# A change to a kernel

A Trainium2 kernel in Tile for eight cores. Each change is traced through the code before it is run; then its result is given, and at the end why.

## The inputs

From the reference program:

~~~python
kernel_name = 'mk_decoder_preln_d1_seqx_r8_6a9439'
~~~

The reference program's inputs, by name, type and shape, before any split over the cores:

~~~text
x: bfloat16 [4, 256, 128]
ctx_1024: bfloat16 [4, 64, 128]
L0_attn_w_qkv: bfloat16 [128, 384]
L0_attn_ln_w: bfloat16 [128]
L0_attn_w_proj: bfloat16 [128, 128]
L0_xattn_ln_gamma: bfloat16 [128]
L0_xattn_ln_beta: bfloat16 [128]
L0_xattn_w_q: bfloat16 [128, 1024]
L0_xattn_w_kv: bfloat16 [128, 2048]
L0_xattn_w_out: bfloat16 [1024, 128]
L0_xattn_b_out: bfloat16 [128]
L0_xattn_gate: bfloat16 [1]
L0_ffn_router_w: bfloat16 [16, 128]
L0_ffn_bias: bfloat16 [16]
L0_ffn_gate_w: bfloat16 [16, 128, 128]
L0_ffn_up_w: bfloat16 [16, 128, 128]
L0_ffn_down_w: bfloat16 [16, 128, 128]
L0_ffn_sh_gate_w: bfloat16 [128, 256]
L0_ffn_sh_up_w: bfloat16 [128, 256]
L0_ffn_sh_down_w: bfloat16 [256, 128]
~~~

## The kernel

This version passes the check below.

~~~python
import ml_dtypes
import numpy as np
import concourse.bass as bass
import concourse.tile as tile
from concourse import mybir
DP = ("core_a", "core_b", "hbm")
F32 = mybir.dt.float32
F32R = mybir.dt.float32r
F16 = mybir.dt.float16
BF = mybir.dt.bfloat16
I32 = mybir.dt.int32
ALU = mybir.AluOpType
ACT = mybir.ActivationFunctionType
AX = mybir.AxisListType
def input_shard_spec():
    return {
        "x": (("core_a", "core_b"), "hbm", None),
        "ctx_1024": (("core_a", "core_b"), None, None),
    }
def _consts():
    p = np.arange(128)
    mask_t = np.where((p[:, None] % 32) > np.arange(32)[None, :], -1e30, 0.0)
    mask_s = np.where(np.arange(32)[None, :] > (p[:, None] % 32), -1e30, 0.0)
    ones_bd = (p[:, None] // 32 == (np.arange(128)[None, :] // 8) % 4).astype(np.float64)
    blk2 = (p[:, None] // 64 == np.arange(2)[None, :]).astype(np.float64)
    c = np.concatenate([mask_t, mask_s, ones_bd, blk2], axis=1)
    return np.ascontiguousarray(c.astype(ml_dtypes.bfloat16))
def kernel(tc: tile.TileContext, ins: dict, outs: list) -> None:
    nc = tc.nc
    sp = nc.sync
    P = 128
    cst = nc.inline_tensor(_consts(), name="kconsts")
    low = nc.inline_tensor(
        np.ascontiguousarray(np.broadcast_to(np.r_[-2.0 - np.arange(16) * 2.0**-19, 3e38], (128, 17)).astype(np.float32)), name="klow"
    )
    with tc.sbuf_pool(name="sb", bufs=1) as sb, tc.psum_pool(name="ps", bufs=1) as ps:
        def st(shape, dt, name):
            return sb.tile(list(shape), dt, name=name)
        def bank(i, shape, dt, name):
            return ps.tile(list(shape), dt, name=name, tag="b%d" % i)
        mine = st([P, 128], BF, "mine")
        every = st([P, 8, 128], BF, "every")
        ET = mybir.EngineType
        with tc.manual_schedule(engines={ET.PE, ET.DVE, ET.Activation, ET.Pool, ET.SP}):
            _body(tc, nc, ins, st, bank, cst, low, mine)
        with tc.collective(replica_groups=[list(range(8))], shared_outs=[every[:]], sems=1) as cc:
            (recv,) = cc.sems
            cc.remote_dma_broadcast_einops(every[:], mine[:], remote_sem=recv, repeat="R (q i) f -> S (R q) i f", sizes={"i": 8})
            cc.wait_inc(recv, 16, acquire=[every[:]])
        sp.dma_start(
            out=outs[0][:, :, :].flatten_outer_dims().rearrange("(p i) f -> p i f", i=8), in_=every[:]
        )
def _body(tc, nc, ins, st, bank, cst, low, mine):
    P = 128
    pe, act, dve, pool, sp = nc.tensor, nc.scalar, nc.vector, nc.gpsimd, nc.sync
    x_sb = st([P, 128], BF, "x_sb")
    wqkv = st([P, 384], BF, "wqkv")
    ctx = st([64, 128], BF, "ctx")
    cs_t = st([P, 194], BF, "cs_t")
    lnw = st([P, 128], BF, "lnw")
    wkv = st([P, 2048], BF, "wkv")
    wq2 = st([P, 1024], BF, "wq2")
    wp = st([P, 128], BF, "wp")
    wo2 = st([P, 8, 128], BF, "wo2")
    gb = st([P, 2], BF, "gb")
    gate = st([P, 1], BF, "gate")
    bo = st([1, 128], BF, "bo")
    rw = st([16, 128], BF, "rw")
    rbias = st([P, 16], BF, "rbias")
    masked = st([P, 17], F32, "masked")
    gw = st([P, 18, 128], BF, "gw")
    uw = st([P, 18, 128], BF, "uw")
    dw = st([P, 18, 128], BF, "dw")
    sp.dma_start(out=x_sb[:], in_=ins["x"][:, :, :].flatten_outer_dims())
    act.dma_start(out=wqkv[:], in_=ins["L0_attn_w_qkv"][:, :])
    sp.dma_start(out=ctx[:], in_=ins["ctx_1024"][:, :, :].flatten_outer_dims())
    act.dma_start(out=lnw[:], in_=ins["L0_attn_ln_w"][:].unsqueeze(0).broadcast_to([P, 128]))
    sp.dma_start(out=cs_t[:], in_=cst[:, :])
    sp.dma_start(out=wkv[:], in_=ins["L0_xattn_w_kv"][:, :])
    sp.dma_start(out=wq2[:], in_=ins["L0_xattn_w_q"][:, :])
    sp.dma_start(out=wp[:], in_=ins["L0_attn_w_proj"][:, :])
    sp.dma_start(out=wo2[:], in_=ins["L0_xattn_w_out"][:, :].rearrange("(j p) n -> p j n", p=128))
    sp.dma_start(out=gw[:, 16:18, :], in_=ins["L0_ffn_sh_gate_w"][:, :].rearrange("d (s f) -> d s f", s=2))
    sp.dma_start(out=uw[:, 16:18, :], in_=ins["L0_ffn_sh_up_w"][:, :].rearrange("d (s f) -> d s f", s=2))
    sp.dma_start(out=gw[:, 0:16, :], in_=ins["L0_ffn_gate_w"][:, :, :].rearrange("e d f -> d e f"))
    sp.dma_start(out=uw[:, 0:16, :], in_=ins["L0_ffn_up_w"][:, :, :].rearrange("e d f -> d e f"))
    sp.dma_start(out=dw[:, 16:18, :], in_=ins["L0_ffn_sh_down_w"][:, :].rearrange("(s f) d -> f s d", s=2))
    sp.dma_start(out=dw[:, 0:16, :], in_=ins["L0_ffn_down_w"][:, :, :].rearrange("e f d -> f e d"))
    ident_t = st([P, 128], BF, "ident")
    id16_t = st([P, 128], F16, "id16")
    onesf = st([P, 128], BF, "onesf")
    kh = st([P, 4, 136], F16, "kh")
    kl = st([P, 4, 136], F16, "kl")
    vh = st([P, 4, 136], F16, "vh")
    vl = st([P, 4, 136], F16, "vl")
    qh = st([P, 4, 160], F16, "qh")
    ql = st([P, 4, 160], F16, "ql")
    dve.memset(onesf[:], 1.0)
    pool.affine_select(
        out=ident_t[:], in_=onesf[:], pattern=[[-1, 128]], compare_op=ALU.is_equal, fill=0.0, base=0, channel_multiplier=1
    )
    pool.tensor_copy(id16_t[:], ident_t[:])
    ident, id16, ones = ident_t[:], id16_t[:], onesf[:]
    c5 = st([P, 4], F32, "c5")
    dve.memset(c5[:, 1:2], 1e-10)
    dve.memset(c5[:, 2:3], -0.5)
    for t in (kh, qh, kl, ql, vh, vl):
        dve.memset(t[:].rearrange("p a x -> p (a x)").bitcast(F32), 0.0)
    pool.dma_start(out=gb[:, 0:1], in_=ins["L0_xattn_ln_gamma"][:].unsqueeze(1))
    pool.dma_start(out=gb[:, 1:2], in_=ins["L0_xattn_ln_beta"][:].unsqueeze(1))
    pool.dma_start(out=gate[:], in_=ins["L0_xattn_gate"][:].unsqueeze(0).broadcast_to([P, 1]))
    w2 = st([P, 128], F32, "w2")
    pool.tensor_tensor(out=w2[:], in0=lnw[:], in1=lnw[:], op=ALU.mult)
    pool.dma_start(out=bo[:], in_=ins["L0_xattn_b_out"][:].unsqueeze(0))
    pool.dma_start(out=rw[:], in_=ins["L0_ffn_router_w"][:, :])
    pool.dma_start(out=rbias[:], in_=ins["L0_ffn_bias"][:].unsqueeze(0).broadcast_to([P, 16]))
    pool.dma_start(out=masked[:], in_=low[:, :])
    mask_t = cs_t[:, 0:32]
    mask_s = cs_t[:, 32:64]
    ones_bd = cs_t[:, 64:192]
    blk2 = cs_t[:, 192:194]
    act.preload_act_table_set("natural_log_exp_and_others")
    def kview(t):
        return t[:, :, 0:128].rearrange("p a (r e) -> p a r e", e=32)[:, :, :, 0:8]
    def qview(t):
        return t[:, :, 0:32]
    def kflat(t, a):
        return t[:].rearrange("p a x -> p (a x)")[:, a * 128:(a + 1) * 128]
    x1t = bank(5, [P, 128], F32, "x1")
    x1 = x1t[:]
    fill_rhs = ones.unsqueeze(1).broadcast_to([P, 2, 128])
    wcount = [0]
    def warm(n, b):
        t = bank(b, [P, 256], F32, "warm%d" % wcount[0])
        wcount[0] += 1
        for k in range(n):
            pe.matmul(t[:], ones, fill_rhs, start=True, stop=True)
    warm(8, 7)
    xT_ps = bank(0, [P, 128], BF, "xT_ps")
    pe.transpose(xT_ps[:], x_sb[:], ident)
    xT = st([P, 128], BF, "xT")
    dve.tensor_copy(xT[:], xT_ps[:])
    pe.matmul(x1, ident, x_sb[:], start=True, stop=False, skip_group_check=True)
    warm(1, 7)
    cs_ps = bank(2, [P, 384], F32, "cs_ps")
    csb = st([P, 384], F32, "csb")
    qkv = bank(1, [P, 384], F32, "qkv")
    sl = [slice(128, 256), slice(0, 128), slice(256, 384)]
    for i in range(2):
        pe.matmul(cs_ps[:, sl[i]], ones, wqkv[:, sl[i]], start=True, stop=True)
    for i in range(3):
        pe.matmul(qkv[:, sl[i]], xT[:], wqkv[:, sl[i]], start=True, stop=True)
    cs2_ps = bank(4, [P, 128], F32, "cs2_ps")
    pe.matmul(cs2_ps[:], ones, wqkv[:, sl[2]], start=True, stop=True)
    act.copy(csb[:, sl[0]], cs_ps[:, sl[0]])
    act.copy(csb[:, sl[1]], cs_ps[:, sl[1]])
    act.copy(csb[:, sl[2]], cs2_ps[:])
    cT_ps = bank(6, [P, 64], BF, "cT_ps")
    pe.transpose(cT_ps[:], ctx[:], ident[0:64, 0:64])
    cT = st([P, 64], BF, "cT")
    ST = bank(3, [P, 512], F32, "ST")
    pe.matmul(ST[:], ident, mask_t.unsqueeze(1).broadcast_to([P, 16, 32]), start=True, stop=False)
    warm(4, 7)
    stt = st([P, 6], F32, "stt")
    mv = st([P, 2], F32, "mv")
    nmu = st([P, 1], F32, "nmu")
    epsp = st([P, 1], F32, "epsp")
    qk = st([P, 2, 128], F32, "qk")
    ss = st([P, 3], F32, "ss")
    junk = st([P, 2, 128], F32, "junk")
    dve.bn_stats(stt[:], x_sb[:])
    dve.bn_aggr(mv[:], stt[:])
    dve.tensor_scalar(out=nmu[:], in0=mv[:, 0:1], scalar1=-1.0, scalar2=None, op0=ALU.mult)
    dve.tensor_scalar(out=epsp[:], in0=mv[:, 1:2], scalar1=1e-5, scalar2=1e-6, op0=ALU.add, op1=ALU.mult)
    dve.tensor_scalar(out=ss[:, 2:3], in0=mv[:, 1:2], scalar1=1e-5, scalar2=128.0 * (1.0 - 1e-6), op0=ALU.add, op1=ALU.mult)
    dve.scalar_tensor_tensor(out=qk[:, 1, :], in0=csb[:, 128:256], scalar=nmu[:], in1=qkv[:, 128:256], op0=ALU.mult, op1=ALU.add)
    act.activation(out=junk[:, 1, :], in_=qk[:, 1, :], func=ACT.Square, accum_out=ss[:, 1:2])
    dve.scalar_tensor_tensor(out=qk[:, 0, :], in0=csb[:, 0:128], scalar=nmu[:], in1=qkv[:, 0:128], op0=ALU.mult, op1=ALU.add)
    dve.scalar_tensor_tensor(
        out=junk[:, 0, :], in0=qk[:, 0, :], scalar=1.0, in1=qk[:, 0, :], op0=ALU.mult, op1=ALU.mult, accum_out=ss[:, 0:1]
    )
    lns = st([P, 3], F32, "lns")
    rqk = st([P, 3], F32, "rqk")
    act.activation(out=lns[:], in_=ss[:], func=ACT.Ln, bias=epsp[:], scale=1.0 / 128)
    act.activation(out=rqk[:], in_=lns[:], func=ACT.Exp, scale=-0.5)
    kw = st([P, 128], F32, "kw")
    vc = st([P, 128], F32, "vc")
    dve.scalar_tensor_tensor(out=kw[:], in0=qk[:, 1, :], scalar=float(8.0**-0.5), in1=w2[:], op0=ALU.mult, op1=ALU.mult)
    dve.scalar_tensor_tensor(out=vc[:], in0=csb[:, 256:384], scalar=nmu[:], in1=qkv[:, 256:384], op0=ALU.mult, op1=ALU.add)
    kr = "p (r a d) -> p a r d"
    qr = "p (r e) -> p r e"
    kw_v = kw[:].rearrange(kr, r=4, a=4)
    vc_v = vc[:].rearrange(kr, r=4, a=4)
    q_v = qk[:, 0, :].rearrange(qr, r=4)
    dve.tensor_scalar(out=kview(kh), in0=kw_v, scalar1=rqk[:, 1:2], scalar2=None, op0=ALU.mult)
    act.activation(out=qview(qh), in_=q_v, func=ACT.Copy, scale=rqk[:, 0:1])
    kn = st([P, 128], F32, "kn")
    qn = st([P, 128], F32, "qn")
    vn = st([P, 128], F32, "vn")
    act.activation(out=qn[:], in_=qk[:, 0, :], func=ACT.Copy, scale=rqk[:, 0:1])
    dve.tensor_scalar(out=kn[:], in0=kw[:], scalar1=rqk[:, 1:2], scalar2=None, op0=ALU.mult)
    dve.tensor_tensor(out=kview(kl), in0=kn[:].rearrange(kr, r=4, a=4), in1=kview(kh), op=ALU.subtract)
    pool.tensor_tensor(out=qview(ql), in0=qn[:].rearrange(qr, r=4), in1=qview(qh), op=ALU.subtract)
    act.activation(out=kview(vh), in_=vc_v, func=ACT.Copy, scale=rqk[:, 2:3])
    def gv(t):
        return t[:].rearrange("p g (a k) -> p a g k", k=32)
    def pv(t, o):
        return t[:, o:o + 4, :].rearrange("p a (g k) -> p a g k", k=32)
    S = bank(1, [P, 512], F32, "S")
    thk_ps = bank(0, [P, 4, 128], F16, "thk_ps")
    thq_ps = bank(4, [P, 4, 128], F16, "thq_ps")
    tlk_ps = bank(2, [P, 4, 128], F16, "tlk_ps")
    kTh = st([P, 4, 128], F16, "kTh")
    qTh = st([P, 4, 128], F16, "qTh")
    kTl = st([P, 4, 128], F16, "kTl")
    qTl = st([P, 4, 128], F16, "qTl")
    pe.matmul(S[:], ident, mask_s.unsqueeze(1).broadcast_to([P, 16, 32]), start=True, stop=False)
    warm(3, 7)
    for t, src in ((thk_ps, kh), (thq_ps, qh), (tlk_ps, kl)):
        for a in range(4):
            pe.transpose(t[:, a, :], kflat(src, a), id16)
    dve.tensor_copy(cT[:], cT_ps[:])
    vbh = st([P, 4, 128], F16, "vbh")
    vbl = st([P, 4, 128], F16, "vbl")
    def vb_mm(src, dst):
        for g in range(4):
            for a in range(4):
                pe.matmul(dst[32 * a:32 * a + 32, g, :], ident[:, 32 * g:32 * g + 32], kflat(src, a), start=True, stop=True)
    vbh_ps = bank(7, [P, 4, 128], F32, "vbh_ps")
    vb_mm(vh, vbh_ps)
    tlq_ps = bank(6, [P, 4, 128], F16, "tlq_ps")
    for a in range(4):
        pe.transpose(tlq_ps[:, a, :], kflat(ql, a), id16)
    dve.tensor_copy(gv(kTh), pv(thk_ps, 0))
    dve.tensor_copy(gv(qTh), pv(thq_ps, 0))
    dve.tensor_scalar(out=vn[:], in0=vc[:], scalar1=rqk[:, 2:3], scalar2=None, op0=ALU.mult)
    pool.tensor_tensor(out=kview(vl), in0=vn[:].rearrange(kr, r=4, a=4), in1=kview(vh), op=ALU.subtract)
    act.copy(gv(kTl), pv(tlk_ps, 0))
    act.copy(gv(qTl), pv(tlq_ps, 0))
    k2_ps = bank(0, [P, 8, 64], F32, "k2_ps")
    for g in range(4):
        pe.matmul(S[:, 128 * g:128 * g + 128], qTh[:, g, :], kTh[:, g, :], start=False, stop=(g == 3))
    for g in range(4):
        pe.matmul(ST[:, 128 * g:128 * g + 128], kTh[:, g, :], qTh[:, g, :], start=False, stop=False)
    for j in range(8):
        pe.matmul(k2_ps[:, j, :], wkv[:, 128 * j:128 * j + 128], cT[:], start=True, stop=True)
    for kt, qt in ((kTl, qTh),):
        for g in range(4):
            pe.matmul(ST[:, 128 * g:128 * g + 128], kt[:, g, :], qt[:, g, :], start=False, stop=False)
    for kt, qt in ((kTh, qTl),):
        for g in range(4):
            pe.matmul(ST[:, 128 * g:128 * g + 128], kt[:, g, :], qt[:, g, :], start=False, stop=False)
    tg = st([P, 2], F32, "tg")
    bt = st([1, 128], F32R, "bt")
    one1 = st([1, 128], F32R, "one1")
    pool.tensor_copy(one1[:], onesf[0:1, :])
    nm = st([P, 16], BF, "nm")
    dve.tensor_reduce(nm[:], S[:].rearrange("p (g k) -> p g k", k=32), axis=AX.X, op=ALU.max, negate=True)
    k2 = st([P, 8, 64], F16, "k2")
    v2 = st([P, 8, 64], F16, "v2")
    act.activation(out=tg[:, 0:1], in_=gate[:], func=ACT.Exp, scale=2.0)
    act.activation(out=k2[:], in_=k2_ps[:], func=ACT.Copy, scale=0.125)
    for g in range(4):
        for a in range(4):
            i = 4 * g + a
            pe.matmul(
                ST[32 * a:32 * a + 32, 128 * g:128 * g + 128],
                nm[:, i:i + 1].broadcast_to([P, 32]),
                ident,
                start=False,
                stop=(g == 3),
            )
    vbl_ps = bank(2, [P, 4, 128], F32, "vbl_ps")
    vb_mm(vl, vbl_ps)
    v2_ps = bank(6, [P, 8, 64], F32, "v2_ps")
    for j in range(8):
        pe.matmul(v2_ps[:, j, :], wkv[:, 1024 + 128 * j:1024 + 128 * j + 128], cT[:], start=True, stop=True)
    PT = st([P, 4, 128], F16, "PT")
    act.activation(out=PT[:].rearrange("p g c -> p (g c)"), in_=ST[:], func=ACT.Exp)
    wqT_ps = bank(1, [P, 4, 128], BF, "wqT_ps")
    wqT2_ps = bank(3, [P, 4, 128], BF, "wqT2_ps")
    for j in range(4):
        pe.transpose(wqT_ps[:, j, :], wq2[:, 128 * j:128 * j + 128], ident)
    wqT = st([P, 8, 128], BF, "wqT")
    dve.tensor_copy(vbh[:], vbh_ps[:])
    dve.tensor_copy(vbl[:], vbl_ps[:])
    dve.tensor_scalar(out=tg[:, 0:1], in0=tg[:, 0:1], scalar1=1.0, scalar2=None, op0=ALU.add)
    dve.tensor_copy(wqT[:, 0:4, :], wqT_ps[:])
    dve.reciprocal(tg[:, 1:2], tg[:, 0:1])
    dve.tensor_scalar(out=tg[:, 0:1], in0=tg[:, 1:2], scalar1=-2.0, scalar2=1.0, op0=ALU.mult, op1=ALU.add)
    L_ps = bank(0, [P, 128], F32, "L_ps")
    for r in range(4):
        pe.matmul(
            L_ps[32 * r:32 * r + 32, :], ones_bd[:, 32 * r:32 * r + 32], PT[:, :, 32 * r:32 * r + 32], start=True, stop=True
        )
    rL = st([P, 128], F32, "rL")
    lnL = st([P, 128], F32, "lnL")
    act.activation(out=lnL[:], in_=L_ps[:], func=ACT.Ln)
    act.activation(out=rL[:], in_=lnL[:], func=ACT.Exp, scale=-1.0)
    act.copy(v2[:], v2_ps[:])
    yT = bank(4, [P, 128], F32, "yT")
    for g in range(4):
        for vb, first in ((vbh, True), (vbl, False)):
            for r in range(4):
                o = yT[32 * r:32 * r + 32, 32 * g:32 * g + 32]
                pe.matmul(o, vb[:, g, 32 * r:32 * r + 32], PT[:, g, 32 * r:32 * r + 32], start=first, stop=not first)
    for j in range(4):
        pe.transpose(wqT2_ps[:, j, :], wq2[:, 512 + 128 * j:640 + 128 * j], ident)
    wpr = st([P, 128], F32R, "wpr")
    pool.tensor_copy(wpr[:], wp[:])
    gbf = st([P, 2], F32, "gbf")
    pool.tensor_copy(gbf[:], gb[:])
    gs = st([P, 8], F32, "gs")
    pool.memset(gs[:, 4:8], -3e38)
    th1 = st([P, 17], F32, "th1")
    pool.memset(th1[:, 16:17], 2e-20)
    bias2 = st([P, 4, 2, 4], F32, "bias2")
    bias2v = bias2[:].rearrange("p g d e -> p g (d e)")
    for d in range(2):
        pool.tensor_scalar(
            out=bias2[:, :, d, :], in0=rbias[:].rearrange("p (g e) -> p g e", e=4), scalar1=2.0, scalar2=1.0, op0=ALU.mult, op1=ALU.add
        )
    yn = st([P, 128], F32R, "yn")
    dve.tensor_tensor(out=yn[:], in0=yT[:], in1=rL[:], op=ALU.mult)
    dve.tensor_copy(wqT[:, 4:8, :], wqT2_ps[:])
    dve.tensor_scalar(out=bt[:], in0=bo[:], scalar1=tg[0:1, 0:1], scalar2=None, op0=ALU.mult)
    G = st([P, 2, 512], F16, "G")
    U = st([P, 2, 4, 128], F16, "U")
    gps = [bank(2, [P, 8, 64], F32, "gp0"), bank(0, [P, 8, 64], F32, "gp1")]
    for j in range(8):
        for par in range(2):
            pe.matmul(
                gps[par][:, j, :], wqT[64 * par:64 * par + 64, j, :], k2[64 * par:64 * par + 64, j, :], start=True, stop=True
            )
    pe.matmul(x1, yn[:], wpr[:], start=False, stop=True, skip_group_check=True)
    act.copy(G[:, 0, :], gps[0][:].rearrange("p j k -> p (j k)"))
    act.copy(G[:, 1, :], gps[1][:].rearrange("p j k -> p (j k)"))
    def layer_stats(src, tag):
        s6 = st([P, 6], F32, "s6" + tag)
        m2 = st([P, 2], F32, "m2" + tag)
        dve.bn_stats(s6[:], src)
        dve.bn_aggr(m2[:], s6[:])
        return m2
    ups = [bank(6, [P, 4, 128], F32, "up0"), bank(7, [P, 4, 128], F32, "up1")]
    for par in range(2):
        for j in range(8):
            h2 = j % 2
            pe.matmul(
                ups[par][64 * h2:64 * h2 + 64, j // 2, :],
                v2[64 * par:64 * par + 64, j, :],
                wo2[64 * par:64 * par + 64, j, :],
                start=True,
                stop=True,
            )
    rwT_ps = bank(3, [P, 16], BF, "rwT_ps")
    pe.transpose(rwT_ps[:], rw[:], ident[0:16, 0:16])
    warm(8, 4)
    mv2 = layer_stats(x1, "b")
    ln2 = st([P, 1], F32, "ln2")
    rstd2 = st([P, 1], F32, "rstd2")
    act.activation(out=ln2[:], in_=mv2[:, 1:2], func=ACT.Ln, bias=c5[:, 1:2], scale=1.0 + 1e-5)
    act.activation(out=rstd2[:], in_=ln2[:], func=ACT.Exp, scale=-0.5)
    rwT = st([P, 16], BF, "rwT")
    act.activation(out=rwT[:], in_=rwT_ps[:], func=ACT.Copy, scale=0.5)
    act.activation(out=U[:, 0, :, :], in_=ups[0][:], func=ACT.Copy, scale=tg[:, 0:1])
    act.activation(out=U[:, 1, :, :], in_=ups[1][:], func=ACT.Copy, scale=tg[:, 0:1])
    xn2 = st([P, 128], F16, "xn2")
    dve.tensor_scalar(out=xn2[:], in0=x1, scalar1=mv2[:, 0:1], scalar2=rstd2[:], op0=ALU.subtract, op1=ALU.mult)
    xn2_ps = bank(3, [P, 128], F16, "xn2_ps")
    pe.transpose(xn2_ps[:], xn2[:], id16)
    xnT = st([P, 128], F16, "xnT")
    warm(3, 4)
    dve.tensor_scalar(out=xnT[:], in0=xn2_ps[:], scalar1=gbf[:, 0:1], scalar2=gbf[:, 1:2], op0=ALU.mult, op1=ALU.add)
    S2 = [bank(1, [P, 512], F32, "S2a"), bank(4, [P, 512], F32, "S2b")]
    ST2 = [bank(2, [P, 4, 128], F32, "ST2a"), bank(0, [P, 4, 128], F32, "ST2b")]
    for par in range(2):
        pe.matmul(S2[par][:], xnT[:], G[:, par, :], start=True, stop=True)
    for par in range(2):
        for jj in range(4):
            pe.matmul(ST2[par][:, jj, :], G[:, par, 128 * jj:128 * jj + 128], xnT[:], start=(jj == 0), stop=False)
    nm2 = st([P, 2, 8], BF, "nm2")
    PT2 = st([P, 2, 4, 128], F16, "PT2")
    rl = st([P, 16], F16, "rl")
    PN = st([P, 2, 4, 128], F16, "PN")
    l_ps = [None, None]
    rlB = [None, None]
    for par in range(2):
        dve.tensor_reduce(nm2[:, par, :], S2[par][:].rearrange("p (h k) -> p h k", k=64), axis=AX.X, op=ALU.max, negate=True)
        for j in range(8):
            h2 = j % 2
            pe.matmul(
                ST2[par][64 * h2:64 * h2 + 64, j // 2, :],
                nm2[:, par, j:j + 1].broadcast_to([P, 64]),
                ident,
                start=False,
                stop=(j >= 6),
            )
        act.activation(out=PT2[:, par, :, :], in_=ST2[par][:], func=ACT.Exp)
        if par == 0:
            pe.matmul(x1, one1[:], bt[:], start=False, stop=False, skip_group_check=True)
            rs_ps = bank(3, [P, 16], F32, "rs_ps")
            pe.matmul(rs_ps[:], ones, rwT[:], start=True, stop=True)
            nrs = st([P, 16], F32, "nrs")
            warm(2, 7)
    warm(3, 7)
    dve.tensor_scalar(out=nrs[:], in0=rs_ps[:], scalar1=-1.0, scalar2=None, op0=ALU.mult)
    act.preload_act_table_set("silu_and_others")
    def denominators_mm(par):
        l_ps[par] = bank(3 if par == 0 else 1, [P, 8], F32, "l_ps%d" % par)
        for jj in range(4):
            pe.matmul(l_ps[par][:, 2 * jj:2 * jj + 2], PT2[:, par, jj, :], blk2, start=True, stop=True)
    def recip(par):
        with nc.allow_low_precision(reason="fp16 softmax denominators"):
            dve.reciprocal(rl[:, 8 * par:8 * par + 8], l_ps[par][:])
    def spread(par):
        rlB[par] = bank(6 if par == 0 else 4, [P, 4, 128], F16, "rlB%d" % par)
        for j in range(8):
            h2 = j % 2
            pe.transpose(
                rlB[par][64 * h2:64 * h2 + 64, j // 2, :], rl[:, 8 * par + j:8 * par + j + 1].broadcast_to([P, 64]), id16
            )
    denominators_mm(0)
    recip(0)
    x1T_t = bank(2, [P, 128], F32, "x1T")
    x1T = x1T_t[:]
    pe.matmul(x1T, x_sb[:], ident, start=True, stop=False)
    pe.matmul(x1T, wpr[:], yn[:], start=False, stop=False)
    pe.matmul(x1T, bt[:], one1[:], start=False, stop=False)
    warm(1, 7)
    denominators_mm(1)
    spread(0)
    recip(1)
    dve.tensor_tensor(out=PN[:, 0, :, :], in0=rlB[0][:], in1=PT2[:, 0, :, :], op=ALU.mult)
    spread(1)
    dve.tensor_tensor(out=PN[:, 1, :, :], in0=rlB[1][:], in1=PT2[:, 1, :, :], op=ALU.mult)
    for par in range(2):
        for jj in range(4):
            last = par == 1 and jj == 3
            pe.matmul(x1, PN[:, par, jj, :], U[:, par, jj, :], start=False, stop=last, skip_group_check=True)
        for jj in range(4):
            last = par == 1 and jj == 3
            pe.matmul(x1T, U[:, par, jj, :], PN[:, par, jj, :], start=False, stop=last)
    s63 = st([P, 6], F32, "s6c")
    mv3 = st([P, 2], F32, "m2c")
    xh = st([P, 128], BF, "xh")
    xl = st([P, 128], BF, "xl")
    dve.bn_stats(s63[:], x1)
    act.copy(xh[:], x1T)
    dve.bn_aggr(mv3[:], s63[:])
    rstd3 = st([P, 1], F32, "rstd3")
    v3 = st([P, 1], F32, "v3")
    dve.tensor_scalar(out=v3[:], in0=mv3[:, 1:2], scalar1=1e-5, scalar2=None, op0=ALU.add)
    pool.tensor_tensor(out=rstd3[:], in0=v3[:], in1=c5[:, 2:3], op=ALU.pow)
    dve.tensor_tensor(out=xl[:], in0=x1T, in1=xh[:], op=ALU.subtract)
    warm(4, 7)
    lg = bank(4, [P, 16], F32, "lg")
    pe.matmul(lg[:], xh[:], rwT[:], start=True, stop=False)
    pe.matmul(lg[:], xl[:], rwT[:], start=False, stop=True)
    lgc = st([P, 16], F32, "lgc")
    dve.scalar_tensor_tensor(out=lgc[:], in0=nrs[:], scalar=mv3[:, 0:1], in1=lg[:], op0=ALU.mult, op1=ALU.add)
    th = st([P, 16], F32, "th")
    act.activation(out=th[:], in_=lgc[:], func=ACT.Tanh, scale=rstd3[:])
    hh = st([P, 128], BF, "hh")
    dve.tensor_scalar(out=hh[:], in0=x1, scalar1=mv3[:, 0:1], scalar2=rstd3[:], op0=ALU.subtract, op1=ALU.mult)
    warm(4, 7)
    hT_ps = bank(4, [P, 128], BF, "hT_ps")
    pe.transpose(hT_ps[:], hh[:], ident)
    hT = st([P, 128], BF, "hT")
    act.copy(hT[:], hT_ps[:])
    grp = [(16, 2), (0, 4), (4, 4), (8, 4), (12, 4)]
    GB = [0, 1, 2, 0, 1]
    UB = [3, 6, 7, 3, 6]
    gp_t, up_t, sg_t, a1_t, us_t, a2_t = [{} for _ in range(6)]
    def gateup(i):
        gate_mm(i)
        up_mm(i)
    def gate_mm(i):
        e0, n = grp[i]
        gp_t[i] = bank(GB[i], [P, n, 128], F32, "gps%d" % i)
        for k in range(n):
            pe.matmul(gp_t[i][:, k, :], gw[:, e0 + k, :], hT[:], start=True, stop=True)
    def up_mm(i):
        e0, n = grp[i]
        up_t[i] = bank(UB[i], [P, n, 128], F32, "ups%d" % i)
        for k in range(n):
            pe.matmul(up_t[i][:, k, :], uw[:, e0 + k, :], hT[:], start=True, stop=True)
    def silu(i):
        sg_t[i] = st([P, grp[i][1], 128], BF, "sg%d" % i)
        act.activation(out=sg_t[i][:], in_=gp_t[i][:], func=ACT.Silu)
    def up_copy(i):
        us_t[i] = st([P, grp[i][1], 128], BF, "us%d" % i)
        act.copy(us_t[i][:], up_t[i][:])
    def a1(i, eng):
        a1_t[i] = st([P, grp[i][1], 128], BF, "a1%d" % i)
        eng.tensor_tensor(out=a1_t[i][:], in0=us_t[i][:] if i in us_t else up_t[i][:], in1=sg_t[i][:], op=ALU.mult)
    gateup(0)
    silu(0)
    s2 = st([P, 4, 2, 4], F32, "s2")
    thv = th[:].rearrange("p (g e) -> p g e", e=4)
    dve.tensor_tensor(out=s2[:], in0=thv.unsqueeze(2).broadcast_to([P, 4, 2, 4]), in1=bias2[:], op=ALU.add)
    s2f = s2[:].rearrange("p g d e -> p g (d e)")
    pr = st([P, 4, 6], F32, "pr")
    dve.tensor_tensor(out=pr[:, :, 0:4], in0=s2f[:, :, 0:4], in1=s2f[:, :, 1:5], op=ALU.add)
    dve.tensor_tensor(out=pr[:, :, 4:6], in0=s2f[:, :, 0:2], in1=s2f[:, :, 2:4], op=ALU.add)
    dve.tensor_scalar(out=th1[:, 0:16], in0=th[:], scalar1=1.0, scalar2=None, op0=ALU.add)
    dve.tensor_reduce(gs[:, 0:4], pr[:], axis=AX.X, op=ALU.max)
    gateup(1)
    silu(1)
    gateup(2)
    silu(2)
    up_copy(2)
    a1(2, pool)
    t8 = st([P, 8], F32, "t8")
    dve.max(t8[:], gs[:])
    gm = st([P, 4], I32, "gm")
    dve.tensor_scalar(out=gm[:], in0=gs[:, 0:4], scalar1=t8[:, 1:2], scalar2=None, op0=ALU.is_ge)
    dve.copy_predicated(
        masked[:, 0:16].rearrange("p (g e) -> p g e", e=4), gm[:].unsqueeze(2).broadcast_to([P, 4, 4]), s2f[:, :, 0:4]
    )
    e8 = st([P, 8], F32, "e8")
    dve.max(e8[:], masked[:, 0:16])
    tw = st([P, 17], BF, "tw")
    tws = st([P, 1], F32, "tws")
    dve.scalar_tensor_tensor(out=tw[:], in0=masked[:], scalar=e8[:, 3:4], in1=th1[:], op0=ALU.is_ge, op1=ALU.mult, accum_out=tws[:])
    cB = [bank(4, [P, 8, 128], BF, "cBa"), bank(2, [P, 8, 128], BF, "cBb")]
    def spread_cw(h):
        for e in range(8):
            pe.transpose(cB[h][:, e, :], tw[:, 8 * h + e:8 * h + e + 1].broadcast_to([P, 128]), ident)
    def down(i, src, acc, first, last):
        e0, n = grp[i]
        for k in range(n):
            pe.matmul(acc, src[:, k, :], dw[:, e0 + k, :], start=first and k == 0, stop=last and k == n - 1, skip_group_check=True)
    a1(0, dve)
    a1(1, dve)
    spread_cw(0)
    gate_mm(3)
    silu(3)
    spread_cw(1)
    up_mm(3)
    gate_mm(4)
    silu(4)
    down(0, a1_t[0], x1, False, True)
    x2s = st([P, 128], F32, "x2s")
    up_mm(4)
    up_copy(4)
    act.copy(x2s[:], x1)
    routed = bank(7, [P, 128], F32, "routed")
    def a2(i):
        a2_t[i] = st([P, 4, 128], BF, "a2%d" % i)
        o = 4 * ((i - 1) % 2)
        dve.tensor_tensor(out=a2_t[i][:], in0=cB[(i - 1) // 2][:, o:o + 4, :], in1=a1_t[i][:], op=ALU.mult)
    rtw = st([P, 1], F32, "rtw")
    dve.reciprocal(rtw[:], tws[:])
    dve.tensor_scalar(out=rtw[:], in0=rtw[:], scalar1=2.5, scalar2=None, op0=ALU.mult)
    a2(1)
    a1(3, dve)
    down(1, a2_t[1], routed[:], True, False)
    a2(2)
    down(2, a2_t[2], routed[:], False, False)
    a2(3)
    down(3, a2_t[3], routed[:], False, False)
    a1(4, dve)
    a2(4)
    down(4, a2_t[4], routed[:], False, True)
    dve.scalar_tensor_tensor(out=mine[:], in0=routed[:], scalar=rtw[:], in1=x2s[:], op0=ALU.mult, op1=ALU.add)
~~~

## The check

Each version is built for the chip and then run in the instruction-level simulator with its race detector on. The run must end, and the outputs must be finite and agree with the reference within bounds. A version can fail by a data race, a semaphore race, a deadlock, NaN or inf, wrong values, a read of memory that it has not written, or a refusal by the build. The simulator fills memory that was never written with NaN and refuses most reads of bytes that still belong to an earlier tile. Tile gives a tile its slot at its first write; tiles of one tag take their slots in the order in which the code first writes them, while other ready work may be reordered; a deadlock over slots is found when the kernel is built.

## Change 1, to the kernel above

~~~diff
--- before.py
+++ after.py
@@ -39,17 +39,20 @@
         def bank(i, shape, dt, name):
             return ps.tile(list(shape), dt, name=name, tag="b%d" % i)
         mine = st([P, 128], BF, "mine")
-        every = st([P, 8, 128], BF, "every")
+        every = [st([64, 8, 128], BF, "every%d" % h) for h in range(2)]
         ET = mybir.EngineType
         with tc.manual_schedule(engines={ET.PE, ET.DVE, ET.Activation, ET.Pool, ET.SP}):
             _body(tc, nc, ins, st, bank, cst, low, mine)
-        with tc.collective(replica_groups=[list(range(8))], shared_outs=[every[:]], sems=1) as cc:
-            (recv,) = cc.sems
-            cc.remote_dma_broadcast_einops(every[:], mine[:], remote_sem=recv, repeat="R (q i) f -> S (R q) i f", sizes={"i": 8})
-            cc.wait_inc(recv, 16, acquire=[every[:]])
-        sp.dma_start(
-            out=outs[0][:, :, :].flatten_outer_dims().rearrange("(p i) f -> p i f", i=8), in_=every[:]
-        )
+        out = outs[0][:, :, :].flatten_outer_dims().rearrange("(r h q i) f -> h r q i f", r=8, h=2, i=8)
+        with tc.collective(replica_groups=[list(range(8))], shared_outs=[t[:] for t in every], sems=2) as cc:
+            for h in range(2):
+                cc.remote_dma_broadcast_einops(
+                    every[h][:], mine[64 * h:64 * h + 64, :], remote_sem=cc.sems[h], repeat="R (q i) f -> S (R q) i f", sizes={"i": 8}
+                )
+            for h in range(2):
+                cc.wait_inc(cc.sems[h], 16, acquire=[every[h][:]])
+        for h, eng in enumerate((nc.sync, nc.scalar)):
+            eng.dma_start(out=out[h], in_=every[h][:].rearrange("(r q) i f -> r q i f", r=8))
 def _body(tc, nc, ins, st, bank, cst, low, mine):
     P = 128
     pe, act, dve, pool, sp = nc.tensor, nc.scalar, nc.vector, nc.gpsimd, nc.sync
@@ -91,8 +94,9 @@
     onesf = st([P, 128], BF, "onesf")
     kh = st([P, 4, 136], F16, "kh")
     kl = st([P, 4, 136], F16, "kl")
-    vh = st([P, 4, 136], F16, "vh")
-    vl = st([P, 4, 136], F16, "vl")
+    vh = st([P, 128], F16, "vh")
+    vl = st([P, 128], F16, "vl")
+    sel = st([P, 4, 4, 32], F16, "sel")
     qh = st([P, 4, 160], F16, "qh")
     ql = st([P, 4, 160], F16, "ql")
     dve.memset(onesf[:], 1.0)
@@ -104,8 +108,9 @@
     c5 = st([P, 4], F32, "c5")
     dve.memset(c5[:, 1:2], 1e-10)
     dve.memset(c5[:, 2:3], -0.5)
-    for t in (kh, qh, kl, ql, vh, vl):
+    for t in (kh, qh, kl, ql):
         dve.memset(t[:].rearrange("p a x -> p (a x)").bitcast(F32), 0.0)
+    dve.tensor_copy(sel[:], id16_t[:].rearrange("p (g k) -> p g k", k=32).unsqueeze(2).broadcast_to([P, 4, 4, 32]))
     pool.dma_start(out=gb[:, 0:1], in_=ins["L0_xattn_ln_gamma"][:].unsqueeze(1))
     pool.dma_start(out=gb[:, 1:2], in_=ins["L0_xattn_ln_beta"][:].unsqueeze(1))
     pool.dma_start(out=gate[:], in_=ins["L0_xattn_gate"][:].unsqueeze(0).broadcast_to([P, 1]))
@@ -190,18 +195,16 @@
     kr = "p (r a d) -> p a r d"
     qr = "p (r e) -> p r e"
     kw_v = kw[:].rearrange(kr, r=4, a=4)
-    vc_v = vc[:].rearrange(kr, r=4, a=4)
     q_v = qk[:, 0, :].rearrange(qr, r=4)
     dve.tensor_scalar(out=kview(kh), in0=kw_v, scalar1=rqk[:, 1:2], scalar2=None, op0=ALU.mult)
     act.activation(out=qview(qh), in_=q_v, func=ACT.Copy, scale=rqk[:, 0:1])
     kn = st([P, 128], F32, "kn")
     qn = st([P, 128], F32, "qn")
-    vn = st([P, 128], F32, "vn")
     act.activation(out=qn[:], in_=qk[:, 0, :], func=ACT.Copy, scale=rqk[:, 0:1])
     dve.tensor_scalar(out=kn[:], in0=kw[:], scalar1=rqk[:, 1:2], scalar2=None, op0=ALU.mult)
     dve.tensor_tensor(out=kview(kl), in0=kn[:].rearrange(kr, r=4, a=4), in1=kview(kh), op=ALU.subtract)
     pool.tensor_tensor(out=qview(ql), in0=qn[:].rearrange(qr, r=4), in1=qview(qh), op=ALU.subtract)
-    act.activation(out=kview(vh), in_=vc_v, func=ACT.Copy, scale=rqk[:, 2:3])
+    act.activation(out=vh[:], in_=vc[:], func=ACT.Copy, scale=rqk[:, 2:3])
     def gv(t):
         return t[:].rearrange("p g (a k) -> p a g k", k=32)
     def pv(t, o):
@@ -220,21 +223,13 @@
         for a in range(4):
             pe.transpose(t[:, a, :], kflat(src, a), id16)
     dve.tensor_copy(cT[:], cT_ps[:])
-    vbh = st([P, 4, 128], F16, "vbh")
-    vbl = st([P, 4, 128], F16, "vbl")
-    def vb_mm(src, dst):
-        for g in range(4):
-            for a in range(4):
-                pe.matmul(dst[32 * a:32 * a + 32, g, :], ident[:, 32 * g:32 * g + 32], kflat(src, a), start=True, stop=True)
-    vbh_ps = bank(7, [P, 4, 128], F32, "vbh_ps")
-    vb_mm(vh, vbh_ps)
     tlq_ps = bank(6, [P, 4, 128], F16, "tlq_ps")
     for a in range(4):
         pe.transpose(tlq_ps[:, a, :], kflat(ql, a), id16)
     dve.tensor_copy(gv(kTh), pv(thk_ps, 0))
-    dve.tensor_copy(gv(qTh), pv(thq_ps, 0))
-    dve.tensor_scalar(out=vn[:], in0=vc[:], scalar1=rqk[:, 2:3], scalar2=None, op0=ALU.mult)
-    pool.tensor_tensor(out=kview(vl), in0=vn[:].rearrange(kr, r=4, a=4), in1=kview(vh), op=ALU.subtract)
+    act.copy(gv(qTh)[:, 2:4], pv(thq_ps, 0)[:, 2:4])
+    dve.tensor_copy(gv(qTh)[:, 0:2], pv(thq_ps, 0)[:, 0:2])
+    dve.scalar_tensor_tensor(out=vl[:], in0=vc[:], scalar=rqk[:, 2:3], in1=vh[:], op0=ALU.mult, op1=ALU.subtract)
     act.copy(gv(kTl), pv(tlk_ps, 0))
     act.copy(gv(qTl), pv(tlq_ps, 0))
     k2_ps = bank(0, [P, 8, 64], F32, "k2_ps")
@@ -242,11 +237,18 @@
         pe.matmul(S[:, 128 * g:128 * g + 128], qTh[:, g, :], kTh[:, g, :], start=False, stop=(g == 3))
     for g in range(4):
         pe.matmul(ST[:, 128 * g:128 * g + 128], kTh[:, g, :], qTh[:, g, :], start=False, stop=False)
-    for j in range(8):
-        pe.matmul(k2_ps[:, j, :], wkv[:, 128 * j:128 * j + 128], cT[:], start=True, stop=True)
+    vbh = st([P, 4, 128], F16, "vbh")
+    vbl = st([P, 4, 128], F16, "vbl")
+    def vb_mm(src, dst):
+        for g in range(4):
+            pe.matmul(dst[:, g, :], sel[:, g, :, :].rearrange("p a k -> p (a k)"), src[:], start=True, stop=True)
     for kt, qt in ((kTl, qTh),):
         for g in range(4):
             pe.matmul(ST[:, 128 * g:128 * g + 128], kt[:, g, :], qt[:, g, :], start=False, stop=False)
+    vbh_ps = bank(7, [P, 4, 128], F32, "vbh_ps")
+    vb_mm(vh, vbh_ps)
+    for j in range(8):
+        pe.matmul(k2_ps[:, j, :], wkv[:, 128 * j:128 * j + 128], cT[:], start=True, stop=True)
     for kt, qt in ((kTh, qTl),):
         for g in range(4):
             pe.matmul(ST[:, 128 * g:128 * g + 128], kt[:, g, :], qt[:, g, :], start=False, stop=False)
@@ -282,8 +284,8 @@
     for j in range(4):
         pe.transpose(wqT_ps[:, j, :], wq2[:, 128 * j:128 * j + 128], ident)
     wqT = st([P, 8, 128], BF, "wqT")
-    dve.tensor_copy(vbh[:], vbh_ps[:])
-    dve.tensor_copy(vbl[:], vbl_ps[:])
+    dve.tensor_tensor(out=vbh[:], in0=vbh_ps[:], in1=ones_bd.unsqueeze(1).broadcast_to([P, 4, 128]), op=ALU.mult)
+    dve.tensor_tensor(out=vbl[:], in0=vbl_ps[:], in1=ones_bd.unsqueeze(1).broadcast_to([P, 4, 128]), op=ALU.mult)
     dve.tensor_scalar(out=tg[:, 0:1], in0=tg[:, 0:1], scalar1=1.0, scalar2=None, op0=ALU.add)
     dve.tensor_copy(wqT[:, 0:4, :], wqT_ps[:])
     dve.reciprocal(tg[:, 1:2], tg[:, 0:1])
@@ -327,12 +329,17 @@
     G = st([P, 2, 512], F16, "G")
     U = st([P, 2, 4, 128], F16, "U")
     gps = [bank(2, [P, 8, 64], F32, "gp0"), bank(0, [P, 8, 64], F32, "gp1")]
-    for j in range(8):
+    for j in range(4):
         for par in range(2):
             pe.matmul(
                 gps[par][:, j, :], wqT[64 * par:64 * par + 64, j, :], k2[64 * par:64 * par + 64, j, :], start=True, stop=True
             )
     pe.matmul(x1, yn[:], wpr[:], start=False, stop=True, skip_group_check=True)
+    for j in range(4, 8):
+        for par in range(2):
+            pe.matmul(
+                gps[par][:, j, :], wqT[64 * par:64 * par + 64, j, :], k2[64 * par:64 * par + 64, j, :], start=True, stop=True
+            )
     act.copy(G[:, 0, :], gps[0][:].rearrange("p j k -> p (j k)"))
     act.copy(G[:, 1, :], gps[1][:].rearrange("p j k -> p (j k)"))
     def layer_stats(src, tag):
@@ -396,12 +403,10 @@
                 stop=(j >= 6),
             )
         act.activation(out=PT2[:, par, :, :], in_=ST2[par][:], func=ACT.Exp)
-        if par == 0:
-            pe.matmul(x1, one1[:], bt[:], start=False, stop=False, skip_group_check=True)
-            rs_ps = bank(3, [P, 16], F32, "rs_ps")
-            pe.matmul(rs_ps[:], ones, rwT[:], start=True, stop=True)
-            nrs = st([P, 16], F32, "nrs")
-            warm(2, 7)
+    pe.matmul(x1, one1[:], bt[:], start=False, stop=False, skip_group_check=True)
+    rs_ps = bank(3, [P, 16], F32, "rs_ps")
+    pe.matmul(rs_ps[:], ones, rwT[:], start=True, stop=True)
+    nrs = st([P, 16], F32, "nrs")
     warm(3, 7)
     dve.tensor_scalar(out=nrs[:], in0=rs_ps[:], scalar1=-1.0, scalar2=None, op0=ALU.mult)
     act.preload_act_table_set("silu_and_others")
@@ -433,13 +438,17 @@
     dve.tensor_tensor(out=PN[:, 0, :, :], in0=rlB[0][:], in1=PT2[:, 0, :, :], op=ALU.mult)
     spread(1)
     dve.tensor_tensor(out=PN[:, 1, :, :], in0=rlB[1][:], in1=PT2[:, 1, :, :], op=ALU.mult)
-    for par in range(2):
-        for jj in range(4):
-            last = par == 1 and jj == 3
-            pe.matmul(x1, PN[:, par, jj, :], U[:, par, jj, :], start=False, stop=last, skip_group_check=True)
-        for jj in range(4):
-            last = par == 1 and jj == 3
-            pe.matmul(x1T, U[:, par, jj, :], PN[:, par, jj, :], start=False, stop=last)
+    def u_mm(par, lo, hi):
+        for jj in range(lo, hi):
+            pe.matmul(x1, PN[:, par, jj, :], U[:, par, jj, :], start=False, stop=(par == 1 and jj == 3), skip_group_check=True)
+    def uT_mm(par, lo, hi):
+        for jj in range(lo, hi):
+            pe.matmul(x1T, U[:, par, jj, :], PN[:, par, jj, :], start=False, stop=(par == 1 and jj == 3))
+    u_mm(0, 0, 4)
+    uT_mm(0, 0, 1)
+    u_mm(1, 0, 4)
+    uT_mm(0, 1, 4)
+    uT_mm(1, 0, 4)
     s63 = st([P, 6], F32, "s6c")
     mv3 = st([P, 2], F32, "m2c")
     xh = st([P, 128], BF, "xh")
@@ -468,20 +477,25 @@
     hT = st([P, 128], BF, "hT")
     act.copy(hT[:], hT_ps[:])
     grp = [(16, 2), (0, 4), (4, 4), (8, 4), (12, 4)]
-    GB = [0, 1, 2, 0, 1]
-    UB = [3, 6, 7, 3, 6]
+    GB = [3, 1, 2, 0, 2]
+    UB = [3, 6, 7, 1, 3]
     gp_t, up_t, sg_t, a1_t, us_t, a2_t = [{} for _ in range(6)]
     def gateup(i):
         gate_mm(i)
         up_mm(i)
     def gate_mm(i):
         e0, n = grp[i]
-        gp_t[i] = bank(GB[i], [P, n, 128], F32, "gps%d" % i)
+        if i == 0:
+            both = bank(3, [P, 4, 128], F32, "gups0")
+            gp_t[0], up_t[0] = both[:, 0:2, :], both[:, 2:4, :]
+        else:
+            gp_t[i] = bank(GB[i], [P, n, 128], F32, "gps%d" % i)
         for k in range(n):
             pe.matmul(gp_t[i][:, k, :], gw[:, e0 + k, :], hT[:], start=True, stop=True)
     def up_mm(i):
         e0, n = grp[i]
-        up_t[i] = bank(UB[i], [P, n, 128], F32, "ups%d" % i)
+        if i > 0:
+            up_t[i] = bank(UB[i], [P, n, 128], F32, "ups%d" % i)
         for k in range(n):
             pe.matmul(up_t[i][:, k, :], uw[:, e0 + k, :], hT[:], start=True, stop=True)
     def silu(i):
@@ -519,10 +533,11 @@
     )
     e8 = st([P, 8], F32, "e8")
     dve.max(e8[:], masked[:, 0:16])
+    a1(0, dve)
     tw = st([P, 17], BF, "tw")
     tws = st([P, 1], F32, "tws")
     dve.scalar_tensor_tensor(out=tw[:], in0=masked[:], scalar=e8[:, 3:4], in1=th1[:], op0=ALU.is_ge, op1=ALU.mult, accum_out=tws[:])
-    cB = [bank(4, [P, 8, 128], BF, "cBa"), bank(2, [P, 8, 128], BF, "cBb")]
+    cB = [bank(4, [P, 8, 128], BF, "cBa"), None]
     def spread_cw(h):
         for e in range(8):
             pe.transpose(cB[h][:, e, :], tw[:, 8 * h + e:8 * h + e + 1].broadcast_to([P, 128]), ident)
@@ -530,17 +545,17 @@
         e0, n = grp[i]
         for k in range(n):
             pe.matmul(acc, src[:, k, :], dw[:, e0 + k, :], start=first and k == 0, stop=last and k == n - 1, skip_group_check=True)
-    a1(0, dve)
+    gate_mm(3)
+    up_mm(3)
+    silu(3)
+    spread_cw(0)
     a1(1, dve)
-    spread_cw(0)
-    gate_mm(3)
-    silu(3)
-    spread_cw(1)
-    up_mm(3)
     gate_mm(4)
     silu(4)
     down(0, a1_t[0], x1, False, True)
     x2s = st([P, 128], F32, "x2s")
+    cB[1] = bank(6, [P, 8, 128], BF, "cBb")
+    spread_cw(1)
     up_mm(4)
     up_copy(4)
     act.copy(x2s[:], x1)
~~~

### Trace

1. The hunks in order:
   - Gather: `every` becomes two [64, 8, 128] tiles, with two broadcasts, two semaphores, and two output DMAs on sync and scalar.
   - `vh`, `vl` become [P,128], and a selector `sel` [P,4,4,32] F16 is new.
   - The memset loop drops `vh`, `vl`, and a copy fills `sel`.
   - `vc_v`, `vn` are removed, and `vh` is written densely.
   - `vb_mm` is moved and rewritten, the `qTh` copy is split over ACT and DVE, and `vl` becomes one DVE instruction.
   - `k2_ps` matmuls move after `vb_mm(vh, vbh_ps)`.
   - The `vbh`, `vbl` copies become multiplies by `ones_bd`.
   - The `gps` loop is split around the `x1` matmul.
   - The `bt` and `rs_ps` matmuls leave the `par` loop, and one `warm` goes.
   - The U matmuls are reordered.
   - The FFN bank lists change, and group 0 shares bank 3.
   - `a1(0, dve)` moves earlier, and `cBb` moves from bank 2 to bank 6.

2. Does the gather fill both tiles and the right rows? For h=1 the source is `mine[64:128, :]`, with i=8 and q=8. Rank R lands on partitions 8R to 8R+7; rank 7 ends at 63, inside the tile. Partition 8R+q, index i holds the sender's row 64h+8q+i. The output view has r=8, h=2, q=8, i=8, so its row is 128r+64h+8q+i. For r=7, h=1, q=7, i=7 that is 1023. The mapping agrees and the two DMAs write disjoint rows.

3. Can one semaphore be met by the other half's increments? `remote_sem=cc.sems[h]` is separate per half, and `wait_inc(cc.sems[h], 16, acquire=[every[h][:]])` names its own tile. The eight senders of one half raise one semaphore, as eight senders did for the old single wait of 16. The sharing hazard described in the Trainium skill, DMA: Bandwidth & Descriptors, does not arise. The output DMAs read after the collective block and through tiles it acquired.

4. Is `every[h][:].rearrange("(r q) i f -> r q i f", r=8)` a legal SBUF side? The dims step 8 partitions and 1 partition. The same DMA page warns that a later dim stepping whole partitions is mis-addressed. Here r and q are a contiguous split: 8 times one row per q equals the r step, so together they are one run of 64 partitions. The listed order of elements is the plain order of the tile. Whether the descriptor is folded to that run is not printed. No printed line makes it wrong, so it stays as the residual risk.

5. Does the new `vb_mm` give the old values? `sel[p,g,a,k]` is 1 where p = 32g+k. The product at row 32a+k, group g, is `vh[32g+k, :]`. Formerly `kflat(vh, a)` at 128a read slots 136a+32r+e, hence column 32r+8a+e, zero elsewhere. `ones_bd` is 1 where p//32 equals (column//8)%4. Row 32a+k thus keeps columns 32r+8a+e. Column 9 on row 40 (a=1) stays; on row 0 it becomes zero. The values are equal.

6. Are all bytes written first? `sel` is filled whole from `id16_t`, written by Pool beforehand. `vh[:]` and `vl[:]` are fully written, 128 columns each. `ones_bd` comes from `cs_t`, loaded whole. `vl` is `vc*rqk - vh`, as before. No reader of `vn` or `vc_v` remains. The multiplies take one PSUM input and one SBUF input, which the PSUM rules allow VectorE.

7. Does the split `qTh` copy collide in bank 4? ACT takes a=2:4 and DVE a=0:2 of `thq_ps`. The SBUF destinations are disjoint. The skill page on PSUM says reads by two engines in one bank collide, but Tile orders any two engines within one PSUM tensor's bank, so the two reads are serialised.

8. Moved matmuls: bank 7 is free of the `warm` tile when `vbh_ps` starts, and the DVE read frees it for `up1`. `k2_ps` takes bank 0 after the `kTh` copy. `ST`'s open group is in bank 3, untouched by starts in banks 7 and 0. The `gps` split puts an `x1` write (bank 5) between writes to banks 2 and 0, clearing nothing in use.

9. `bt` into `x1` now follows both `nm2` rounds; the `x1` reads by `bn_stats` and `xn2` are earlier. `rs_ps` follows `xn2_ps` in bank 3 and is read into `nrs` before `l_ps0` needs the bank. DVE runs nm2(0), nm2(1), nrs, recip(0): no inversion. In the U reorder each of `x1` and `x1T` still receives eight matmuls: `uT_mm` covers 0:1, 1:4, then 0:4. `bn_stats` reads bank 5 while PE continues in bank 2.

10. Shared bank 3: `gups0` is 4*128*4 = 2048 bytes, exactly one bank. Gate takes 0:2 and up takes 2:4. Each matmul is its own start/stop group; a start clears bits, not data, so the gate values survive. `silu(0)` reads after `up_mm(0)` within one tensor, so access is ordered. `a1(0)` needs `sg0`, so it follows the ACT read.

11. Slots, in first-write order:
   - b0: ST2b, gps3.
   - b1: l_ps1, gps1, ups3.
   - b2: x1T, gps2, gps4.
   - b3: l_ps0, gups0, ups4.
   - b4: lg, hT_ps, cBa.
   - b6: rlB0, ups1, cBb.
   - b7: warm, ups2, routed.

   PE runs gate3, up3 (waits on silu1), spread 0 (waits on tw), gate4 (waits on silu2), down 0 (waits on a1(0)), spread 1 (waits on a1(1)), up4 (waits on a1(0)). DVE runs a1(0), tw, a1(1), then rtw and a2(1). ACT runs silu 0, 1, 2, up_copy 2, silu 3, 4, up_copy 4. None of a1(0), tw or a1(1) needs a PE instruction later than gateup(2), so no cycle forms.

12. Does any read use a wrong `cB`? `cB[1]` is assigned before `spread_cw(1)`, and a2(3) and a2(4) use it at 0:4 and 4:8. Scores 8 to 15 go there. Group indices match.

13. Nothing found fails on the printed lines. The riskiest new access is the split-partition view in the output DMA; its two partition dims form one uniform run of 64, which closes the value question as far as shown. A pass is expected, with that view as the main doubt.

Verdict before the run: it passes the check (chance of passing: 74 in 100).

### Result

The version read memory that it had not written, or went out of bounds.

~~~text
concourse.bass_interp.WorkerFailure: Worker process crashed during simulation: 2 (exit code 1), 3 (exit code 1), 4 (exit code 1), 5 (exit code 1), 6 (exit code 1), 7 (exit code 1)
Worker 2 raised ValueError: every0_101: access pattern [[8192, 8], [1, 8192]] at element offset 0, with 2-byte elements, spans bytes [0, 16384) of each partition, counted from the tensor's first byte there, but the tensor's bytes there are [0, 2048). On trn2 a run past the end does not wrap into the next partition: it lands on whatever is allocated after the tensor in the same one. Keep the access inside the tensor, or allocate one tensor that covers the whole range
(The other workers' errors are in this exception's `raised`, and on stderr.)
~~~

## Trying a fix

The message names `every0_101`, tile h=0 of the gather, with the pattern [[8192, 8], [1, 8192]]. It comes from `in_=every[h][:].rearrange("(r q) i f -> r q i f", r=8)`. A partition of `every0` holds 8*128 = 1024 elements, the 2048 bytes named. The r step is 8 such rows, 8192 elements, and q, i and f join into one run of 8192 elements, 16384 bytes. Only dim 0 selects partitions, so q runs along one partition. Step 4 raised this view but let it pass. A repair must keep all partitions in dim 0. On the output side r steps 16384 elements and q's eight steps cover 8192, so r and q cannot merge; one DMA per r and half is needed. The other workers' errors are left out.

~~~diff
--- before.py
+++ after.py
@@ -53,5 +53,6 @@
                 cc.wait_inc(cc.sems[h], 16, acquire=[every[h][:]])
         for h, eng in enumerate((nc.sync, nc.scalar)):
-            eng.dma_start(out=out[h], in_=every[h][:].rearrange("(r q) i f -> r q i f", r=8))
+            for r in range(8):
+                eng.dma_start(out=out[h, r, :, :, :], in_=every[h][8 * r:8 * r + 8, :, :])
 def _body(tc, nc, ins, st, bank, cst, low, mine):
     P = 128
~~~

Each source is now 8 whole partitions of 1024 elements, and its target is 64 consecutive output rows starting at 128r+64h, so no run leaves a partition. The 16 DMAs write disjoint rows and read only after their half's wait. The new risk is the larger count of DMAs and the five-index slice of the rearranged output. The first fault stopped the run, so a wrong value in the attention or bank changes may still be hidden. Chance of passing: 82 in 100.

The patched version passed the check.

The run confirms that the 16 output DMAs cure the fault and that nothing else in the change trips the check; the patched version was not run on a chip, and no hunk was tested alone. Given up is the single output DMA per half, now eight. "one DMA per r and half is needed" is too strong: halves split by columns, each gathered into all 128 partitions, would keep `(p i) f -> p i f` and one DMA per half; that was not run.

## Why change 1 failed

The deciding rule is in the message and the Trainium skill's DMA: Bandwidth & Descriptors page: an SBUF operand's partition comes from dim 0 only, and later dims stay in that partition, even past the end of the tile's row. The page reports this as measured on trn2, so a chip would read unrelated bytes and output them. Before the change `in_=every[:]` kept the whole partition axis in dim 0, matched by `(p i) f -> p i f`.

The trace in hindsight. Step 4 went wrong. It cited the right warning, then answered it with "together they are one run of 64 partitions". It left open whether the two partition dims are folded into one, and then said falsely that no printed line makes the view wrong.

Step 13 repeated the claim as what "closes the value question", although step 4 had called it the residual risk. Step 2's row arithmetic is correct as logical indexing but says nothing of how the operand is addressed. The trace named no second fault, and the run shows none: the `sel` and bank changes of steps 5 to 11 stand untouched in the patched version.

To carry over. When a DMA's SBUF side is rearranged so that the partition axis splits into two dims, write out the [step, count] list against the tile's row length. A later dim that steps whole rows is a fault, save in a destination walked through a DGE shape register, and folding cannot be assumed.
